# A change to a kernel

A Trainium2 kernel in raw Bass. Each change is traced through the code before it is run; then its result is given, and at the end why.

## The inputs

From the reference program:

~~~python
kernel_name = 'mk_xattn_ffn_d2_seqx_r4_6f47c1'
~~~

The reference program's inputs, by name, type and shape:

~~~text
x: float32 [16, 256, 512]
ctx_2048: float32 [16, 256, 512]
L0_xattn_Wi: float32 [1536, 16]
L0_xattn_bi: float32 [16]
L0_xattn_Wf: float32 [1536, 16]
L0_xattn_bf: float32 [16]
L0_xattn_ln_scale: float32 [512]
L0_ffn_gate_weight: float32 [32, 512]
L0_ffn_gate_up_proj: float32 [32, 384, 512]
L0_ffn_down_proj: float32 [32, 512, 192]
L0_ffn_merge_groups: int32 [32]
L0_ffn_dominant_experts: int32 [8]
L1_xattn_ssm_kernel: float32 [32, 512]
L1_xattn_D: float32 [32]
L1_ffn_gate_w: float32 [512, 7]
L1_ffn_expert_bias: float32 [7]
L1_ffn_shared_w1: float32 [1, 512, 512]
L1_ffn_shared_w2: float32 [1, 256, 512]
L1_ffn_routed_w1: float32 [7, 512, 512]
L1_ffn_routed_w2: float32 [7, 256, 512]
~~~

## The kernel

This version passes the check below. Parts that the changes do not touch are left out, as marked.

~~~python
import itertools
from contextlib import ExitStack
import concourse.bass as bass
from concourse import mybir
F32 = mybir.dt.float32
BF16 = mybir.dt.bfloat16
I32 = mybir.dt.int32
U32 = mybir.dt.uint32
F32R = mybir.dt.float32r
ALU = mybir.AluOpType
ACT = mybir.ActivationFunctionType
AX = mybir.AxisListType.X
P = 128
# ... lines 14 to 16 left out
        self.run, self.step, self.steps, self.passed = engine, step, 0, {}
    def wait_ge(self, sem, value):
        if value > self.passed.get(id(sem), 0):
            self.run.wait_ge(sem, value)
            self.passed[id(sem)] = value
# ... lines 22 to 27 left out
        self.filled, self.emptied = filled, emptied
        self.count, self.place = [0] * len(filled), {}
    def plan(self, key, bank):
        self.place[key] = (bank, self.count[bank])
        self.count[bank] += 1
    def at(self, *key):
        bank, n = self.place[key]
        return bank, self.filled[bank], self.emptied[bank], n
# ... lines 36 to 48 left out
def build_program(nc, io, shapes):
    B, S, D = shapes["x"]
    T = B * S
    KT = D // P
    NH = shapes["bi"][0]
# ... lines 54 to 56 left out
    CH, L = shapes["ssm"]
    HR = S // CH
    ER = shapes["gate_w"][1]
    FF = shapes["shared_w2"][0]
    CAP = max(1, int(1.0 * T / ER))
    TOKT = T // P
    ST = S // P
    BLK = 4
    NB = BLK * P
    EPS_LN, EPS_X = 1e-5, 1e-6
# ... lines 67 to 71 left out
    ROW = D + 8
    SPAD = -(-CAP // 8) * 8
    main = ExitStack()
    with main:
        named = {}
        def signal(name):
            if name not in named:
                named[name] = main.enter_context(nc.semaphore(name))
            return named[name]
# ... lines 81 to 84 left out
        sp = Queue(nc.sync, signal("sp_step"))
        psum = main.enter_context(nc.psum_tensor("psum", [P, 8 * BANK], F32))
        bank_t = [psum[:, i * BANK:(i + 1) * BANK] for i in range(8)]
        banks = Banks([signal(f"bank{i}_filled") for i in range(8)], [signal(f"bank{i}_emptied") for i in range(8)])
        x2_d = nc.dram_tensor("x2_scratch", [T, D], F32)
        q3_d = nc.dram_tensor("xn3_t_scratch", [D, T], F32)
        xn2_d = nc.dram_tensor("xn2_scratch", [T, D], F32)
        x3_d = nc.dram_tensor("x3_scratch", [T, D], F32)
        rows_d = nc.dram_tensor("rows_scratch", [T + P, ROW], F32)
        kpad_d = nc.dram_tensor("ssm_padded_scratch", [CH, P - 1 + L + 1], F32)
        def sbuf(ctx, name, shape, dt=F32):
            return ctx.enter_context(nc.sbuf_tensor(name, shape, dt))
        ident = sbuf(main, "ident", [P, P])
        ident_b = sbuf(main, "ident_b", [P, P], BF16)
        minus_half = sbuf(main, "minus_half", [P, 2 * NH])
        bn = sbuf(main, "bn", [P, BLK, 6])
        mv = sbuf(main, "mv", [P, BLK, 2])
        rstd = sbuf(main, "rstd", [P, BLK])
# ... lines 103 to 107 left out
        pool.run.affine_select(out=ident[:, :], in_=ident[:, :], compare_op=ALU.not_equal,
                               fill=1.0, base=0, pattern=[[-1, P]], channel_multiplier=1).then_inc(ident_made, 1)
# ... lines 110 to 114 left out
        def norm_statistics(src, n, at=0):
# ... lines 116 to 122 left out
        def norm_inverse(n, nth, at=0):
# ... lines 124 to 130 left out
        with both:
# ... lines 132 to 1060 left out
                sync_second()
# ... lines 1062 to 1067 stand in the diff
        UG = CH // 2
        N = 2 * CH
        NG_ = N // 2
        TILES = TOKT // BLK
        cc = ExitStack()
        with cc:
            def sbc(name, shape, dt=F32):
                return sbuf(cc, name, shape, dt)
# ... lines 1076 to 1079 left out
            qx = [sbc(f"qx{i}", [P, 2, KB, 16]) for i in range(2)]
# ... lines 1081 to 1097 stand in the diff
            query_loaded = [signal(f"query_loaded{i}") for i in range(2)]
# ... lines 1099 to 1106 left out
            summed = signal("terms_summed")
# ... lines 1108 to 1125 stand in the diff
                return (own_moved, 32 * r) if r < HT else (late_moved[r - HT], 0)
# ... lines 1127 to 1131 left out
            def tensor_convolution():
                for turn in turns:
                    kind, n = turn
                    old = before_of[turn]
# ... lines 1136 to 1142 stand in the diff
                        pe.wait_ge(squared, g + 1)
                        pe.wait_ge(multiplied, g + 1)
                        for o in range(KT):
                            out = bank_t[set_of[turn] * KT + o].rearrange("p (b c) -> p b c", c=64)[:, :, 0:NP_]
                            for k in range(o + 1):
# ... lines 1148 to 1158 stand in the diff
                        ins.then_inc(turned, 1)
            def scalar_convolution():
# ... lines 1161 to 1173 left out
                def copy_unit(n):
# ... lines 1175 to 1178 left out
                    act.run.copy(yx[n % 2][:, :, 0:12], y[:, :, 20:4 * HR]).then_inc(copied, 1)
                def normalise(r):
# ... lines 1181 to 1187 stand in the diff
                    kind, n = turn
                    if kind == "unit":
# ... lines 1190 to 1199 stand in the diff
                    g = n // 2
# ... lines 1201 to 1218 left out
                def add_residual(r):
# ... lines 1220 to 1223 left out
                    for j in range(BLK):
                        ins = dve.run.tensor_tensor(x[:, j, :], x[:, j, :], bank_t[set_of["tiles", r] * KT + j], ALU.add)
# ... lines 1226 to 1251 stand in the diff
            def gpsimd_convolution():
# ... lines 1253 to 1260 left out
                def crossed_terms(n):
# ... lines 1262 to 1264 left out
                    pool.wait_ge(summed, n - 1)
                    pool.run.tensor_tensor(window(terms[n % 2][:, :, :, :], 5, [[HR * HR, KB], [HR, HR], [1, 3]]),
                                           window(yx[n % 2][:, :, :], 3, [[44, KB], [4, HR], [3, 3]]),
                                           window(qx[g % 2][:, n % 2, :, :], 5, [[16, KB], [1, HR], [1, 3]]),
# ... lines 1269 to 1277 stand in the diff
                    if kind == "unit":
# ... lines 1279 to 1287 stand in the diff
                    if g >= 2:
# ... lines 1289 to 1304 left out
                def fetch_x2(r):
                    moved, count = x_moved(r)
# ... lines 1307 to 1316 stand in the diff
                    sp.wait_ge(tiles_added, r + 1)
                    sp.run.dma_start(x3p[r], xl_of[r]).then_inc(moved, 16)
                def store_rows(r):
                    sp.wait_ge(row_normalised, r + 1)
                    sp.run.dma_start(rows_p[r], rows[:, r * BLK:(r + 1) * BLK, :]).then_inc(rows_stored, 16)
# ... lines 1322 to 1326 left out
                fetch_toep(2)
# ... lines 1328 to 1333 stand in the diff
                        sp.run.dma_start(io["out"][T:T + P, :], fill[:, 0:D]).then_inc(fill_stored, 16)
# ... lines 1335 to 1343 stand in the diff
                        if p == 6:
# ... lines 1345 to 1363 left out
        with dd:
            def sbd(name, shape, dt=F32):
                return sbuf(dd, name, shape, dt)
            FT = FF // P
# ... lines 1368 to 1373 left out
            CN = TOKT // 2
# ... lines 1375 to 1382 left out
            sg = [sbd(f"sg{i}", [P, NB]) for i in range(2)]
# ... lines 1384 to 1393 stand in the diff
            before = sbd("before", [P, ER, ER])
            gt = sbd("gt", [P, 8, ER, ER])
            score = sbd("score", [P, 2, ER, CN])
# ... lines 1397 to 1412 left out
            tile_no = sbd("tile_no", [P, TOKT * 2], BF16)
# ... lines 1414 to 1418 left out
            hot_hi = [sbd(f"hot_hi{i}", [P, 3, HOT, COLS], BF16) for i in range(2)]
# ... lines 1420 to 1433 stand in the diff
            hidden_high = signal("hidden_high")
# ... lines 1435 to 1438 left out
            route_patterns = signal("route_patterns")
# ... lines 1440 to 1448 left out
            hot_scaled = signal("hot_scaled")
# ... lines 1450 to 1465 stand in the diff
            for c in range(2 * TOKT // HOT):
                links.append(([("hot", c)], [("table", c - 1)] if c else []))
# ... lines 1468 to 1488 stand in the diff
                    later += [("split", (blk + 1) * BLK + j) for j in range(BLK)]
# ... lines 1490 to 1516 left out
            order.append(("out_add", NBLK - 1, BLK - 1))
# ... lines 1518 to 1535 stand in the diff
                    banks.plan((name,), 6)
# ... lines 1537 to 1548 left out
                return w2_raw[:, i - KT, :], [w[:, i - KT, :] for w in w2s[n % 2]]
# ... lines 1550 to 1557 stand in the diff
# ... lines 1558 to 1564 left out
                for name, *at in order:
                    if name == "turn":
# ... lines 1567 to 1569 left out
                        for k in range(KT):
                            ins = pe.run.transpose(bank_t[bank][:, k * P:(k + 1) * P], rows[:, i, k * P:(k + 1) * P], ident[:, :])
# ... lines 1572 to 1586 stand in the diff
# ... lines 1587 to 1592 left out
# ... lines 1593 to 1598 stand in the diff
# ... lines 1599 to 1602 left out
                        pe.run.matmul(bank_t[bank][0:Q, 1:2], lower_m, cnt[:, 1:2], start=True, stop=True).then_inc(filled, 1)
# ... lines 1604 to 1642 left out
                    elif name == "slot_turn":
                        e, i = at
# ... lines 1645 to 1654 stand in the diff
                        for j in range(NT):
# ... lines 1656 to 1669 left out
            def scalar_late():
# ... lines 1671 to 1681 left out
                for name, *at in order:
# ... lines 1683 to 1686 left out
                    elif name == "weights":
# ... lines 1688 to 1693 left out
                        elif n > 2:
                            bank, filled, emptied, m = banks.at("routed", n - 3, NT - 1)
# ... lines 1696 to 1711 stand in the diff
                        act.run.copy(xts[blk % 2][0][:, :, j * P:(j + 1) * P], turned(i)).then_inc(split_high, 1)
# ... lines 1713 to 1737 left out
            def vector_late():
                dve.run.memset(none[:, :], 0.0)
                dve.run.memset(cand[:, :].bitcast(F32), 2.0 ** -63)
                dve.run.memset(aff_row[:, :, ER:ROW - D], 0.0)
# ... lines 1742 to 1754 stand in the diff
# ... lines 1755 to 1757 left out
                    dve.run.tensor_tensor(pr[:, 0:w], sg[f][:, 0:w], bank_t[bank][:, 0:w], ALU.mult).then_inc(emptied, 1)
# ... lines 1759 to 1773 left out
                for name, *at in order:
                    if name == "weights":
# ... lines 1776 to 1778 left out
# ... lines 1779 to 1795 stand in the diff
# ... lines 1796 to 1803 left out
                    elif name == "mask":
# ... lines 1805 to 1813 stand in the diff
                        if i:
                            decide(i - 1)
                        else:
                            bank, filled, emptied, n = banks.at("score_turn")
                            dve.wait_ge(filled, n + 1)
                            dve.run.tensor_copy(score_t[:, :], bank_t[bank][0:Q, 0:QN]).then_inc(emptied, 1)
# ... lines 1820 to 1841 left out
                    elif name == "number":
                        bank, filled, emptied, n = banks.at("place")
                        dve.wait_ge(filled, n + 1)
                        dve.run.tensor_tensor(room[:, 0:1], first_slot[:, :], bank_t[bank][0:Q, 0:1], ALU.add).then_inc(emptied, 1)
# ... lines 1846 to 1848 left out
# ... lines 1849 to 1858 stand in the diff
# ... lines 1859 to 1921 left out
                    elif name == "routed":
# ... lines 1923 to 1926 left out
# ... lines 1927 to 1933 stand in the diff
                pool.run.affine_select(out=before[:, :, :], in_=before[:, :, :], compare_op=ALU.is_gt,
                                       fill=0.0, base=0, pattern=[[1, ER], [-1, ER]], channel_multiplier=0
                                       ).then_inc(route_patterns, 1)
                for a in (same, lower):
                    pool.run.affine_select(out=a[:, :, :], in_=a[:, :, :], compare_op=ALU.is_ge, fill=0.0, base=0,
                                           pattern=[[-CN, ER], [0, CN]], channel_multiplier=1).then_inc(route_blocks, 1)
                pool.wait_ge(route_blocks, 1)
                pool.run.affine_select(out=same[:, :, :], in_=same[:, :, :], compare_op=ALU.is_ge, fill=0.0, base=CN - 1,
                                       pattern=[[CN, ER], [0, CN]], channel_multiplier=-1).then_inc(route_patterns, 1)
                pool.wait_ge(route_blocks, 2)
                pool.run.affine_select(out=lower[:, :, :], in_=lower[:, :, :], compare_op=ALU.is_gt, fill=0.0, base=0,
                                       pattern=[[CN, ER], [1, CN]], channel_multiplier=-1).then_inc(route_patterns, 1)
                exact = dict(allow_small_or_imprecise_dtypes=True)
# ... lines 1947 to 1971 stand in the diff
                        bank, filled, emptied, m = banks.at(name, e, i)
                        pool.wait_ge(emptied, m + 1)
                        if e == 0:
                            pool.wait_ge(out_stored[0], 16 * EARLY)
                            pool.wait_ge(out_stored[1], 16 * (NBLK - EARLY))
# ... lines 1977 to 1983 left out
            def sync_late():
                def load_expert(n):
                    a, c = w_order[n]
# ... lines 1987 to 1995 stand in the diff
                        load_expert(at[0] + 1)
# ... lines 1997 to 2018 stand in the diff
                    sp.wait_ge(added, 16 * ER)
# ... lines 2020 to 2025 left out
def kernel(**inputs):
# ... lines 2027 to 2030 left out
    B, S, D = a["x"].shape
    T = B * S
    NH = a["L0_xattn_bi"].shape[0]
    ctx = a["ctx_2048"].reshape(T, D)
    ctx_t = np.ascontiguousarray(ctx.T)
    CH = a["L1_xattn_ssm_kernel"].shape[0]
# ... lines 2037 to 2054 left out
    io = {k: nc.dram_tensor("in_" + k, list(v.shape), mybir.dt.from_np(v.dtype), kind="ExternalInput").ap()
          for k, v in arrays.items()}
# ... lines 2057 to 2063 left out
~~~

## The check

Each version is built for the chip and then run in the instruction-level simulator with its race detector on. The run must end, and the outputs must be finite and agree with the reference within bounds. A version can fail by a data race, a semaphore race, a deadlock, NaN or inf, wrong values, a read of memory that it has not written, or a refusal by the build. The simulator fills memory that was never written with NaN and refuses most reads of bytes that still belong to an earlier tile.

## Change 1, to the kernel above

~~~diff
--- before.py
+++ after.py
@@ -1062,6 +1062,15 @@
             nc.all_engine_barrier()
         late = main.enter_context(ExitStack())
         rows = sbuf(late, "rows", [P, TOKT, D])
+        aff_row = sbuf(late, "aff", [P, TOKT, ROW - D])
+        aff = aff_row[:, :, 0:ER]
+        gw = sbuf(late, "gw", [P, KT, ER])
+        eb = sbuf(late, "eb", [P, ER])
+        gate_loaded = signal("gate_loaded")
+        rows_stored = signal("rows_stored")
+        def by_block(a):
+            v = a.rearrange("(h s j t p) d -> h t s p j d", h=2, s=2, j=BLK, p=P)
+            return [v[r // 4, r // 2 % 2, r % 2] for r in range(TOKT // BLK)]
         HB = B // 2
         KB = KT * HB
         NP_ = HR * (HR // 2) + HR // 2
@@ -1081,17 +1090,16 @@
             yx = [sbc(f"yx{i}", [P, KB, 11 * 4]) for i in range(2)]
             terms = [sbc(f"terms{i}", [P, KB, HR, HR]) for i in range(2)]
             fill = sbc("fill", [P, ROW])
-            less_mean = sbc("less_mean", [P, BLK])
+            less_mean = [sbc(f"less_mean{i}", [P, BLK]) for i in range(2)]
+            row_rstd = [sbc(f"row_rstd{i}", [P, BLK]) for i in range(2)]
             x_own = sbc("x_own", [P, BLK, D])
             x_late = [a[:, :, :].rearrange("p n c -> p (n c)")[:, 0:BLK * D].rearrange("p (t c) -> p t c", t=BLK)
                       for a in kv]
-            x_late += [a[:, :, :, :].rearrange("p n j c -> p (n j c)").rearrange("p (t c) -> p t c", t=BLK) for a in terms]
-            HT = TILES // 2
+            HT = TILES - 2
+            READY = N // (TILES // 2)
             xl_of = [x_own[:, :, :]] * HT + x_late
             qd = q3_d[:, :].rearrange("(k p) n -> p k n", p=P)
-            x2p = x2_d[:, :].rearrange("(g t p) d -> g p t d", p=P, t=BLK)
-            rows_p = rows_d[0:T, 0:D].rearrange("(g t p) d -> g p t d", p=P, t=BLK)
-            x3p = x3_d[:, :].rearrange("(g t p) d -> g p t d", p=P, t=BLK)
+            x2p, rows_p, x3p = by_block(x2_d[:, :]), by_block(rows_d[0:T, 0:D]), by_block(x3_d[:, :])
             fill_zeroed = signal("fill_zeroed")
             fill_stored = signal("fill_stored")
             kx_loaded = [signal(f"kx_loaded{i}") for i in range(2)]
@@ -1108,18 +1116,24 @@
             turned = signal("tokens_turned")
             tiles_added = signal("tokens_added")
             own_moved = signal("x_own_loaded_then_stored")
-            late_moved = [signal(f"x_late{i}_loaded_then_stored") for i in range(HT)]
+            late_moved = [signal(f"x_late{i}_loaded_then_stored") for i in range(TILES - HT)]
             row_norm_variance = signal("row_norm_variance")
             row_norm_scale = signal("row_norm_scale")
             row_norm_inverse = signal("row_norm_inverse")
             row_normalised = signal("row_normalised")
-            rows_stored = signal("rows_stored")
+            rows_in_banks = signal("rows_in_banks")
+            rows_turned = signal("rows_turned")
+            logits_made = signal("logits_made")
+            logits_read = signal("logits_read")
             turns = []
             for n in range(N):
                 turns.append(("unit", n))
-                if n >= CH and (n - CH) % (CH // HT) == 2:
-                    turns.append(("tiles", (n - CH) // (CH // HT)))
-            turns += [("tiles", HT + r) for r in range(HT)]
+                if n >= READY and n % 8 == 2:
+                    turns.append(("tiles", (n - READY) // 8))
+                if n >= 36 and n % 8 in (6, 7) and n < 52:
+                    turns.append((("turn", "logits")[n % 8 - 6], (n - 36) // 8))
+            turns += [("turn", 2), ("turn", 3), ("logits", 2), ("tiles", 6), ("tiles", 7), ("logits", 3), ("turn", 4), ("turn", 5),
+                      ("logits", 4), ("logits", 5)]
             set_of = {turn: i % 2 for i, turn in enumerate(turns)}
             before_of = {turn: (turns[i - 2] if i >= 2 else None) for i, turn in enumerate(turns)}
             def x_moved(r):
@@ -1136,7 +1150,7 @@
                     if old and old[0] == "unit":
                         pe.wait_ge(copied, old[1] + 1)
                     elif old:
-                        pe.wait_ge(tiles_added, old[1] + 1)
+                        pe.wait_ge({"tiles": tiles_added, "turn": rows_turned, "logits": logits_read}[old[0]], old[1] + 1)
                     if kind == "unit":
                         g, w = n // 2, toep[n % 3]
                         pe.wait_ge(toep_loaded[n % 3], 16 * (n // 3 + 1))
@@ -1148,11 +1162,27 @@
                                 pairs = kv[g % 2][:, n % 2 * KB + k * HB:n % 2 * KB + (k + 1) * HB, :]
                                 ins = pe.run.matmul(out, w[:, (o - k) * P:(o - k + 1) * P], pairs, start=(k == 0), stop=(k == o))
                         ins.then_inc(convolved, 1)
+                    elif kind == "turn":
+                        pe.wait_ge(row_normalised, n + 1)
+                        for j in range(BLK):
+                            for k in range(KT):
+                                ins = pe.run.transpose(bank_t[set_of[turn] * KT + j][:, k * P:(k + 1) * P],
+                                                       rows[:, n * BLK + j, k * P:(k + 1) * P], ident[:, :])
+                        ins.then_inc(rows_in_banks, 1)
+                    elif kind == "logits":
+                        pe.wait_ge(rows_turned, n + 1)
+                        pe.wait_ge(gate_loaded, 32)
+                        for j in range(BLK):
+                            for k in range(KT):
+                                ins = pe.run.matmul(bank_t[set_of[turn] * KT][:, j * ER:(j + 1) * ER],
+                                                    rows[:, n * BLK + j, k * P:(k + 1) * P], gw[:, k, :],
+                                                    start=(k == 0), stop=(k == KT - 1))
+                        ins.then_inc(logits_made, 1)
                     else:
-                        half, r = n // HT, n % HT
-                        pe.wait_ge(summed, CH * (half + 1))
+                        half = n // (TILES // 2)
+                        pe.wait_ge(summed, READY * (n // 2 + 1))
                         for j in range(BLK):
-                            c = (r * BLK + j) * P
+                            c = (n % 2 * BLK + j) * S + n // 2 % 2 * P
                             for k in range(KT):
                                 ins = pe.run.transpose(bank_t[set_of[turn] * KT + j][:, k * P:(k + 1) * P],
                                                        q_half[half][:, k, c:c + P], ident[:, :])
@@ -1181,7 +1211,7 @@
                     act.wait_ge(row_norm_inverse, r + 1)
                     for j in range(BLK):
                         ins = act.run.activation(rows[:, r * BLK + j, :], xl_of[r][:, j, :], ACT.Identity,
-                                                 bias=less_mean[:, j:j + 1], scale=rstd[:, j:j + 1])
+                                                 bias=less_mean[r % 2][:, j:j + 1], scale=row_rstd[r % 2][:, j:j + 1])
                     ins.then_inc(row_normalised, 1)
                 prepare(0)
                 for turn in turns:
@@ -1190,10 +1220,16 @@
                         if n % 2 == 0 and n // 2 + 1 < NG_:
                             prepare(n // 2 + 1)
                         copy_unit(n)
-                        if n >= CH and (n - CH) % (CH // HT) == 5:
-                            normalise((n - CH) // (CH // HT))
-                    elif n >= HT:
-                        normalise(n)
+                        if n >= READY and n % 8 == 5:
+                            normalise((n - READY) // 8)
+                    elif kind == "turn":
+                        act.wait_ge(rows_in_banks, n + 1)
+                        act.wait_ge(rows_stored, 16 * (n + 1))
+                        for j in range(BLK):
+                            ins = act.run.copy(rows[:, n * BLK + j, :], bank_t[set_of[turn] * KT + j])
+                        ins.then_inc(rows_turned, 1)
+                for r in range(HT, TILES):
+                    normalise(r)
             def vector_convolution():
                 dve.run.memset(fill[:, :], 0.0).then_inc(fill_zeroed, 1)
                 def near_terms(n):
@@ -1226,26 +1262,32 @@
                     ins.then_inc(tiles_added, 1)
                 def statistics(r):
                     dve.wait_ge(tiles_added, r + 1)
-                    dve.wait_ge(row_normalised, r)
+                    dve.wait_ge(row_normalised, r - 1)
                     for j in range(BLK):
                         ins = dve.run.bn_stats(bn[:, j, :], xl_of[r][:, j, :])
                     dve.settle(ins)
                     for j in range(BLK):
                         ins = dve.run.bn_aggr(mv[:, j, :], bn[:, j, :])
                     dve.settle(ins)
-                    dve.run.tensor_scalar(less_mean[:, :], mv[:, :, 0], -1.0, None, ALU.mult)
-                    dve.run.tensor_scalar(rstd[:, :], mv[:, :, 1], EPS_LN, None, ALU.add).then_inc(row_norm_variance, 1)
+                    dve.run.tensor_scalar(less_mean[r % 2][:, :], mv[:, :, 0], -1.0, None, ALU.mult)
+                    dve.run.tensor_scalar(row_rstd[r % 2][:, :], mv[:, :, 1], EPS_LN, None, ALU.add).then_inc(row_norm_variance, 1)
                 for turn in turns:
                     kind, n = turn
                     if kind == "unit":
                         near_terms(n)
                         if n > 0:
                             sum_terms(n - 1)
-                        if n >= CH and (n - CH) % (CH // HT) == 3:
-                            statistics((n - CH) // (CH // HT))
+                        if n >= READY and n % 8 == 3:
+                            statistics((n - READY) // 8)
                         if n == N - 1:
                             sum_terms(n)
-                    else:
+                    elif kind == "logits":
+                        dve.wait_ge(logits_made, n + 1)
+                        dve.wait_ge(gate_loaded, 32)
+                        dve.run.tensor_tensor(aff[:, n * BLK:(n + 1) * BLK, :],
+                                              bank_t[set_of[turn] * KT][:, 0:BLK * ER].rearrange("p (t n) -> p t n", n=ER),
+                                              eb[:, :].unsqueeze(1).broadcast_to([P, BLK, ER]), ALU.add).then_inc(logits_read, 1)
+                    elif kind == "tiles":
                         add_residual(n)
                         if n >= HT:
                             statistics(n)
@@ -1269,9 +1311,9 @@
                                            ALU.mult).then_inc(crossed, 1)
                 def inverse(r):
                     pool.wait_ge(row_norm_variance, r + 1)
-                    pool.run.tensor_tensor(rstd[:, :], rstd[:, :], minus_half[:, 0:BLK], ALU.pow).then_inc(row_norm_scale, 1)
+                    pool.run.tensor_tensor(row_rstd[r % 2][:, :], row_rstd[r % 2][:, :], minus_half[:, 0:BLK], ALU.pow).then_inc(row_norm_scale, 1)
                     pool.wait_ge(row_norm_scale, r + 1)
-                    pool.run.tensor_tensor(less_mean[:, :], less_mean[:, :], rstd[:, :], ALU.mult).then_inc(row_norm_inverse, 1)
+                    pool.run.tensor_tensor(less_mean[r % 2][:, :], less_mean[r % 2][:, :], row_rstd[r % 2][:, :], ALU.mult).then_inc(row_norm_inverse, 1)
                 pair_products(0)
                 for turn in turns:
                     kind, n = turn
@@ -1279,9 +1321,9 @@
                         if n % 2 == 0 and n // 2 + 1 < NG_:
                             pair_products(n // 2 + 1)
                         crossed_terms(n)
-                        if n >= CH and (n - CH) % (CH // HT) == 4:
-                            inverse((n - CH) // (CH // HT))
-                    elif n >= HT:
+                        if n >= READY and n % 8 == 4:
+                            inverse((n - READY) // 8)
+                    elif kind == "tiles" and n >= HT:
                         inverse(n)
             def sync_convolution():
                 def fetch_pairs(g):
@@ -1307,10 +1349,8 @@
                     if 0 < r < HT:
                         sp.wait_ge(moved, count)
                         sp.wait_ge(row_normalised, r)
-                    elif HT <= r < HT + 2:
+                    elif r >= HT:
                         sp.wait_ge(convolved, N)
-                    elif r >= HT + 2:
-                        sp.wait_ge(summed, N)
                     sp.run.dma_start(xl_of[r], x2p[r]).then_inc(moved, 16)
                 def store_x3(r):
                     moved, count = x_moved(r)
@@ -1328,6 +1368,9 @@
                 for n in range(N):
                     if n == 4:
                         fetch_queries(1)
+                        sp.run.dma_start(gw[:, :, :], io["gate_w"].rearrange("(k p) n -> p k n", p=P)).then_inc(gate_loaded, 16)
+                        sp.run.dma_start(eb[:, :], io["expert_bias"].rearrange("(a n) -> a n", a=1).broadcast_to([P, ER])
+                                         ).then_inc(gate_loaded, 16)
                     if n == 8:
                         sp.wait_ge(fill_zeroed, 1)
                         sp.run.dma_start(rows_d[T:T + P, :], fill[:, :]).then_inc(fill_stored, 16)
@@ -1335,9 +1378,9 @@
                     if n % 2 == 0 and n // 2 + 2 < NG_:
                         fetch_pairs(n // 2 + 2)
                     fetch_toep(n + 3)
-                    if n >= CH - 1:
-                        m, p = divmod(n - CH, CH // HT)
-                        if p == CH // HT - 1 and m + 1 < HT:
+                    if n >= READY - 1:
+                        m, p = divmod(n - READY, 8)
+                        if p == 7 and m + 1 < HT:
                             fetch_x2(m + 1)
                         if p == 4:
                             store_x3(m)
@@ -1384,10 +1427,6 @@
             pr = sbd("pr", [P, NB])
             hidden_t = [sbd(f"hidden_{c}", [P, FT, SPAD], F32R) for c in "hl"]
             xts = [[sbd(f"xt{i}_{c}", [P, KT, SPAD], F32R) for c in "hl"] for i in range(2)]
-            gw = sbd("gw", [P, KT, ER])
-            eb = sbd("eb", [P, ER])
-            aff_row = sbd("aff", [P, TOKT, ROW - D])
-            aff = aff_row[:, :, 0:ER]
             rank = sbd("rank", [P, TOKT, ER])
             mask = sbd("mask", [P, TOKT, ER])
             tmp = sbd("tmp", [P, TOKT, ER])
@@ -1420,14 +1459,14 @@
             found = sbd("found", [P, 3, COLS])
             ids = sbd("ids", [P, COLS], I32)
             flat_rows = rows[:, :, :].rearrange("p t d -> p (t d)")
-            xg = [flat_rows[:, i * ROW:(i + 1) * ROW] for i in range(2 * NT)]
-            yg = [rows[:, 3 * BLK + i, :] for i in range(NT)]
+            SETS = 3
+            xg = [flat_rows[:, i * ROW:(i + 1) * ROW] for i in range(SETS * NT)]
+            yg = [rows[:, 4 * BLK + i, :] for i in range(NT)]
             same_m = same[:, :, :].rearrange("q e c -> q (e c)")
             lower_m = lower[:, :, :].rearrange("q e c -> q (e c)")
             w_order = [(io["shared_w1"], io["shared_w2"])] + [(io["routed_w1"][e], io["routed_w2"][e]) for e in range(ER)]
-            x3b = x3_d[:, :].rearrange("(g t p) d -> g p t d", p=P, t=BLK)
-            outb = io["out"][0:T, :].rearrange("(g t p) d -> g p t d", p=P, t=BLK)
-            gate_loaded = signal("gate_loaded")
+            x3b, outb, affb = by_block(x3_d[:, :]), by_block(io["out"][0:T, :]), by_block(rows_d[0:T, D:ROW])
+            SEEN = (NBLK - 2) * BLK
             expert_loaded = signal("expert_weights_loaded")
             expert_high = signal("expert_weight_high")
             expert_low = signal("expert_weight_low")
@@ -1450,16 +1489,16 @@
             table_part = signal("table_part")
             ids_ready = signal("ids_ready")
             x3_loaded = [signal(f"x3_loaded{i}") for i in range(2)]
-            EARLY = 5
+            EARLY = 6
             out_stored = [signal("out_stored_early"), signal("out_stored_late")]
-            slots_loaded = [signal(f"slots_loaded{i}") for i in range(2)]
+            slots_loaded = [signal(f"slots_loaded{i}") for i in range(SETS)]
             slots_high = signal("slots_high")
             out_added = [signal(f"out_added{i}") for i in range(NT)]
             def rows_of(i):
                 return min(P, SPAD - i * P)
             def turned(i):
                 return rows[:, i, :].rearrange("p (k n) -> p k n", k=KT)
-            links = [([("affinity", 1), ("rank", 2)], []), ([("rank", 3), ("mask",)], [("score_turn",)])]
+            links = [([("affinity", 1), ("rank", SEEN // 8)], []), ([("mask",)], [("score_turn",)])]
             links += [([("count", i)], [("total", i)]) for i in range(len(BITS))]
             links += [([("final",)], [("final_total",)]), ([("choose",)], [("place",)]), ([("number",)], [("slots_turn",)]),
                       ([("slots",)], [])]
@@ -1468,21 +1507,16 @@
             links.append(([], [("table", 2 * TOKT // HOT - 1)]))
             links.append(([("ids",)] + [("gather", e, i) for e in range(2) for i in range(NT)], []))
             links = iter(links)
-            order = [("turn", i) for i in range(BLK)]
-            for blk in range(NBLK):
-                for j in range(BLK):
-                    i = blk * BLK + j
-                    if i + BLK < TOKT:
-                        order.append(("turn", i + BLK))
-                    order.append(("logits", i))
-                    if blk in (5, 6):
-                        order.append(("split", i - 5 * BLK))
-                if 0 < blk <= PIECES:
-                    order.append(("weights", 0, blk - 1))
-                if blk == 3:
-                    order.append(("affinity", 0))
-                if blk in (4, 5):
-                    order.append(("rank", blk - 4))
+            order = [("turn", SEEN + i) for i in range(BLK)] + [("affinity", 0)]
+            for j in range(2 * BLK):
+                i = SEEN + j
+                if i + BLK < TOKT:
+                    order.append(("turn", i + BLK))
+                order.append(("logits", i))
+                if j < PIECES:
+                    order.append(("weights", 0, j))
+                order.append(("split", j))
+            order += [("rank", c) for c in range(SEEN // 8)]
             for blk in range(NBLK):
                 later = []
                 if 0 < blk < NBLK - 1:
@@ -1518,18 +1552,18 @@
             for e in range(ER):
                 turns_ = [("slot_turn", e + 1, i) for i in range(NT)] if e + 1 < ER else []
                 weights_ = [("weights", e + 2, i) for i in range(PIECES)] if e + 2 <= ER else []
+                if e + 2 < ER:
+                    order += [("gather", e + 2, i) for i in range(NT)]
                 for part in range(4):
                     order.append(("expert", e, part // 2, part % 2))
                     order += turns_[part:part + (2 if part == 3 else 1)]
                     order += weights_[(0, 1, 3, 4)[part]:(1, 3, 4, 6)[part]]
                 order += [("routed", e, i) for i in range(NT)]
-                if e + 2 < ER:
-                    order += [("gather", e + 2, i) for i in range(NT)]
             for name, *at in order:
                 if name == "turn":
                     banks.plan((name, *at), 4 + at[0] % 2)
-                elif name == "logits" and at[0] % (TOKT // 2) == 0:
-                    banks.plan((name, at[0] // (TOKT // 2)), 7 - at[0] // (TOKT // 2))
+                elif name == "logits" and at[0] == SEEN:
+                    banks.plan((name,), 6)
                 elif name in ("score_turn", "total", "final_total", "place", "slots_turn"):
                     banks.plan((name, *at), 7)
                 elif name == "table" and at[0] == 0:
@@ -1550,8 +1584,6 @@
             def call_of(e, c):
                 return NBLK + 2 * e + c
             def tensor_late():
-                pe.wait_ge(route_patterns, 9)
-                pe.wait_ge(gate_loaded, 32)
                 def hidden_product(call, n, f, half_, ks, c0, w, xt):
                     bank, filled, emptied, m = banks.at("hidden", call, f, half_)
                     pe.wait_ge(expert_low, (n + 1) * PIECES)
@@ -1572,15 +1604,15 @@
                         ins.then_inc(filled, 1)
                     elif name == "logits":
                         i = at[0]
-                        half, j = divmod(i, TOKT // 2)
+                        j = i - SEEN
                         bank, filled, emptied, n = banks.at("turn", i)
                         pe.wait_ge(emptied, n + 1)
-                        bank, filled, emptied, n = banks.at(name, half)
+                        bank, filled, emptied, n = banks.at(name)
                         pe.wait_ge(emptied, n)
                         for k in range(KT):
                             ins = pe.run.matmul(bank_t[bank][:, j * ER:(j + 1) * ER], turned(i)[:, k, :], gw[:, k, :],
                                                 start=(k == 0), stop=(k == KT - 1))
-                        if j == TOKT // 2 - 1:
+                        if i == TOKT - 1:
                             ins.then_inc(filled, 1)
                     elif name == "score_turn":
                         bank, filled, emptied, n = banks.at(name)
@@ -1593,6 +1625,7 @@
                     elif name == "total":
                         bank, filled, emptied, n = banks.at(name, *at)
                         pe.wait_ge(emptied, n)
+                        pe.wait_ge(route_patterns, 12)
                         pe.wait_ge(counted, at[0] + 1)
                         pe.run.matmul(bank_t[bank][0:Q, 0:1], same_m, cnt[:, 0:1], start=True, stop=True).then_inc(filled, 1)
                     elif name == "final_total":
@@ -1645,10 +1678,10 @@
                         n = rows_of(i)
                         bank, filled, emptied, m = banks.at(name, e, i)
                         pe.wait_ge(emptied, m)
-                        pe.wait_ge(slots_loaded[e % 2], 16 * NT * (e // 2 + 1))
+                        pe.wait_ge(slots_loaded[e % SETS], 16 * NT * (e // SETS + 1))
                         for k in range(KT):
                             ins = pe.run.transpose(bank_t[bank][:, k * P:k * P + n],
-                                                   xg[e % 2 * NT + i][0:n, k * P:(k + 1) * P], ident[0:n, 0:n])
+                                                   xg[e % SETS * NT + i][0:n, k * P:(k + 1) * P], ident[0:n, 0:n])
                         ins.then_inc(filled, 1)
                     elif name == "expert":
                         e, c, f = at
@@ -1696,16 +1729,17 @@
                             act.wait_ge(filled, m + 1)
                         act.run.copy(parts[0], src).then_inc(expert_high, 1)
                     elif name == "affinity":
-                        half = at[0]
-                        a = aff[:, half * TOKT // 2:(half + 1) * TOKT // 2, :]
-                        bank, filled, emptied, n = banks.at("logits", half)
-                        act.wait_ge(emptied, n + 1)
+                        a = aff[:, SEEN:TOKT, :] if at[0] else aff[:, 0:SEEN, :]
+                        if at[0]:
+                            bank, filled, emptied, n = banks.at("logits")
+                            act.wait_ge(emptied, n + 1)
                         act.run.activation(a, a, ACT.Exp, scale=-1.0).then_inc(affinity_exp, 1)
                     elif name == "split":
                         i = at[0]
                         blk, j = i // BLK, i % BLK
-                        bank, filled, emptied, n = banks.at("turn", i)
-                        act.wait_ge(emptied, n + 1)
+                        if i >= SEEN:
+                            bank, filled, emptied, n = banks.at("turn", i)
+                            act.wait_ge(emptied, n + 1)
                         if blk >= 2:
                             bank, filled, emptied, m = banks.at("hidden", blk - 2, FT - 1, 0)
                             act.wait_ge(filled, m + 1)
@@ -1742,13 +1776,12 @@
                 dve.run.memset(before[:, :, :], 1.0)
                 dve.run.memset(same[:, :, :], 1.0)
                 dve.run.memset(lower[:, :, :], 1.0).then_inc(route_zeroed, 1)
-                dve.wait_ge(route_patterns, 9)
+                dve.wait_ge(route_patterns, 12)
                 quotient = refused
                 dve.settle(dve.run.tensor_scalar(quotient[:, :], room[:, 0:1].bitcast(I32), CN.bit_length() - 1, None,
                                                  ALU.arith_shift_right))
                 dve.settle(dve.run.tensor_copy(first_slot[:, :], quotient[:, :]))
                 dve.settle(dve.run.tensor_scalar(first_slot[:, :], first_slot[:, :], float(NT * P), float(P - 1), ALU.mult, ALU.add))
-                dve.wait_ge(gate_loaded, 32)
                 def product_dve(call, f, w):
                     bank, filled, emptied, m = banks.at("hidden", call, f, 1)
                     dve.wait_ge(emptied, m + 1)
@@ -1779,17 +1812,17 @@
                         dve.wait_ge(expert_high, n * PIECES + i + 1)
                         dve.run.tensor_tensor(parts[1], src, parts[0].bitcast(F32), ALU.subtract).then_inc(expert_low, 1)
                     elif name == "affinity":
-                        half = at[0]
-                        a = aff[:, half * TOKT // 2:(half + 1) * TOKT // 2, :]
-                        bank, filled, emptied, n = banks.at("logits", half)
-                        dve.wait_ge(filled, n + 1)
-                        dve.run.tensor_tensor(a, bank_t[bank][:, 0:N7 // 2].rearrange("p (t n) -> p t n", n=ER),
-                                              eb[:, :].unsqueeze(1).broadcast_to([P, TOKT // 2, ER]), ALU.add
-                                              ).then_inc(emptied, 1)
-                        dve.wait_ge(affinity_exp, half + 1)
+                        a = aff[:, SEEN:TOKT, :] if at[0] else aff[:, 0:SEEN, :]
+                        if at[0]:
+                            bank, filled, emptied, n = banks.at("logits")
+                            dve.wait_ge(filled, n + 1)
+                            dve.run.tensor_tensor(a, bank_t[bank][:, 0:(TOKT - SEEN) * ER].rearrange("p (t n) -> p t n", n=ER),
+                                                  eb[:, :].unsqueeze(1).broadcast_to([P, TOKT - SEEN, ER]), ALU.add
+                                                  ).then_inc(emptied, 1)
+                        dve.wait_ge(affinity_exp, at[0] + 1)
                         dve.settle(dve.run.tensor_scalar(a, a, 1.0, None, ALU.add))
                         dve.run.reciprocal(a, a).then_inc(affinity_done, 1)
-                        dve.wait_ge(affinity_done, half + 1)
+                        dve.wait_ge(affinity_done, at[0] + 1)
                     elif name == "rank":
                         c = 8 * at[0]
                         full = [P, 8, ER, ER]
@@ -1805,9 +1838,11 @@
                         dve.settle(dve.run.tensor_tensor(rank[:, :, :], rank[:, :, :], tmp[:, :, :], ALU.add))
                         dve.settle(dve.run.tensor_scalar(mask[:, :, :], rank[:, :, :], 1.5, None, ALU.is_lt))
                         dve.settle(dve.run.tensor_tensor(tmp[:, :, :], aff[:, :, :], mask[:, :, :], ALU.mult))
-                        for g in range(2):
-                            ins = dve.run.scalar_tensor_tensor(score[:, g, :, :].rearrange("p e c -> p c e"), mask[:, g:TOKT:2, :],
-                                                               -1.0, tmp[:, g:TOKT:2, :], ALU.add, ALU.add)
+                        for q in range(4):
+                            own = slice(8 * q, 8 * (q + 1))
+                            ins = dve.run.scalar_tensor_tensor(
+                                score[:, q % 2, :, 8 * (q // 2):8 * (q // 2 + 1)].rearrange("p e c -> p c e"), mask[:, own, :],
+                                -1.0, tmp[:, own, :], ALU.add, ALU.add)
                         ins.then_inc(scored_all, 1)
                     elif name == "count":
                         i = at[0]
@@ -1849,10 +1884,9 @@
                     elif name == "slots":
                         bank, filled, emptied, n = banks.at("slots_turn")
                         dve.wait_ge(filled, n + 1)
-                        taken = tmp[:, :, :].rearrange("p (c g) e -> p g e c", g=2)
-                        for g in range(2):
-                            ins = dve.run.tensor_copy(taken[:, g, :, :],
-                                                      bank_t[bank][:, g * Q:(g + 1) * Q].rearrange("p (e c) -> p e c", e=ER))
+                        for q in range(4):
+                            given = bank_t[bank][:, q % 2 * Q:(q % 2 + 1) * Q].rearrange("p (e c) -> p c e", e=ER)
+                            ins = dve.run.tensor_copy(tmp[:, 8 * q:8 * (q + 1), :], given[:, 8 * (q // 2):8 * (q // 2 + 1), :])
                         ins.then_inc(emptied, 1)
                         dve.wait_ge(emptied, n + 1)
                         for c in range(2):
@@ -1927,7 +1961,7 @@
                         dve.wait_ge(out_added[i], 16 * e)
                         if e == 0:
                             dve.wait_ge(out_stored[0], 16 * EARLY)
-                        dve.run.tensor_scalar(yg[i][0:n, :], bank_t[bank][0:n, :], xg[e % 2 * NT + i][0:n, D + e:D + e + 1], None,
+                        dve.run.tensor_scalar(yg[i][0:n, :], bank_t[bank][0:n, :], xg[e % SETS * NT + i][0:n, D + e:D + e + 1], None,
                                               ALU.mult).then_inc(emptied, 1)
             def gpsimd_late():
                 pool.wait_ge(route_zeroed, 1)
@@ -1947,25 +1981,26 @@
                 pool.run.iota(room[:, 0:1].bitcast(I32), pattern=[[0, 1]], base=0, channel_multiplier=1).then_inc(route_patterns, 1)
                 pool.run.iota(row_no[:, :], pattern=[[0, 1]], base=0, channel_multiplier=1, **exact).then_inc(route_patterns, 1)
                 pool.run.iota(spare[:, :], pattern=[[0, 1]], base=T, channel_multiplier=1, **exact).then_inc(route_patterns, 1)
-                pool.run.iota(tile_no[:, :], pattern=[[1, TOKT], [0, 2]], base=0, channel_multiplier=0, **exact
-                              ).then_inc(route_patterns, 1)
+                for q in range(4):
+                    pool.run.iota(tile_no[:, 16 * q:16 * (q + 1)], pattern=[[2, 8], [0, 2]], base=16 * (q // 2) + q % 2,
+                                  channel_multiplier=0, **exact).then_inc(route_patterns, 1)
                 pool.run.iota(col_lo[:, :], pattern=[[1, P]], base=0, channel_multiplier=0, **exact).then_inc(route_patterns, 1)
                 pool.run.iota(col_hi[:, :], pattern=[[1, COLS]], base=1, channel_multiplier=0, **exact).then_inc(route_patterns, 1)
                 for name, *at in order:
                     if name == "gather":
                         e, i = at
                         n = rows_of(i)
-                        if e >= 2:
-                            bank, filled, emptied, m = banks.at("routed", e - 2, i)
+                        if e >= SETS:
+                            bank, filled, emptied, m = banks.at("routed", e - SETS, i)
                             pool.wait_ge(emptied, m + 1)
                         else:
                             pool.wait_ge(ids_ready, 1)
-                            pool.wait_ge(affinity_stored, 16)
+                            pool.wait_ge(affinity_stored, 16 * NBLK)
                             pool.wait_ge(out_stored[0], 16 * EARLY)
                         pool.run.indirect_dma_start(
-                            out=xg[e % 2 * NT + i][0:n, :], out_offset=None, in_=rows_d[:, :],
+                            out=xg[e % SETS * NT + i][0:n, :], out_offset=None, in_=rows_d[:, :],
                             in_offset=bass.IndirectOffsetOnAxis(ap=ids[0:n, e * NT + i:e * NT + i + 1].bitcast(U32), axis=0),
-                            bounds_check=T + P - 1, oob_is_err=True).then_inc(slots_loaded[e % 2], 16)
+                            bounds_check=T + P - 1, oob_is_err=True).then_inc(slots_loaded[e % SETS], 16)
                     elif name == "routed":
                         e, i = at
                         n = rows_of(i)
@@ -1987,9 +2022,6 @@
                     sp.wait_ge(expert_low, n * PIECES)
                     sp.run.dma_start(w1_raw[:, :, :], a.rearrange("(k p) n -> p k n", p=P)).then_inc(expert_loaded, 16)
                     sp.run.dma_start(w2_raw[:, :, :], c.rearrange("(k p) n -> p k n", p=P)).then_inc(expert_loaded, 16)
-                sp.run.dma_start(gw[:, :, :], io["gate_w"].rearrange("(k p) n -> p k n", p=P)).then_inc(gate_loaded, 16)
-                sp.run.dma_start(eb[:, :], io["expert_bias"].rearrange("(a n) -> a n", a=1).broadcast_to([P, ER])
-                                 ).then_inc(gate_loaded, 16)
                 load_expert(0)
                 for name, *at in order:
                     if name == "weights" and at[1] == PIECES - 1 and at[0] + 1 <= ER:
@@ -1997,22 +2029,22 @@
                     elif name == "split" and at[0] % BLK == BLK - 1:
                         blk = at[0] // BLK
                         sp.wait_ge(split_low, (blk + 1) * BLK)
-                        bank, filled, emptied, n = banks.at("logits", blk // (NBLK // 2))
+                        bank, filled, emptied, n = banks.at("logits")
                         sp.wait_ge(filled, n + 1)
                         sp.wait_ge(x3_loaded[blk % 2], 16 * (blk // 2))
                         sp.run.dma_start(rows[:, blk * BLK:(blk + 1) * BLK, :], x3b[blk]).then_inc(x3_loaded[blk % 2], 16)
                     elif name == "mask":
                         sp.wait_ge(route_zeroed, 1)
                         sp.wait_ge(affinity_done, 2)
-                        sp.run.dma_start(rows_d[0:T, D:ROW].rearrange("(t p) n -> p t n", p=P), aff_row[:, :, :]
-                                         ).then_inc(affinity_stored, 16)
+                        for r in range(NBLK):
+                            sp.run.dma_start(affb[r], aff_row[:, r * BLK:(r + 1) * BLK, :]).then_inc(affinity_stored, 16)
                     elif name == "out_add" and at[1] == BLK - 1:
                         blk = at[0]
                         for j in range(BLK):
                             bank, filled, emptied, n = banks.at("out", blk, j)
                             sp.wait_ge(emptied, n + 1)
                         sp.run.dma_start(outb[blk], rows[:, blk * BLK:(blk + 1) * BLK, :]).then_inc(out_stored[blk // EARLY], 16)
-                sp.wait_ge(affinity_stored, 16)
+                sp.wait_ge(affinity_stored, 16 * NBLK)
                 for i in range(2):
                     sp.wait_ge(out_stored[i], 16 * (EARLY, NBLK - EARLY)[i])
                 for added in out_added:
~~~

### Trace

1. The diff in order:
 - `aff_row`, `gw`, `eb`, `gate_loaded`, `rows_stored` move into the `late` scope; `by_block` regroups token tiles.
 - `less_mean` and `row_rstd` become pairs; `x_late` uses `kv` only; `HT = TILES - 2`; `READY` is added.
 - New semaphores `rows_in_banks`, `rows_turned`, `logits_made`, `logits_read`; new turns "turn" and "logits".
 - The tensor queue gains transposes and gate matmuls; tiles get a new wait and new columns `c`.
 - The scalar queue gains a copy over `rows` after `rows_stored`; `normalise` of the last two moves to the end.
 - The vector queue gains a logits add into `aff`; gpsimd's `inverse` uses the pairs; the sync queue gets a new cadence and gate loads.
 - Late phase: `SETS = 3`, `yg` moved, `EARLY = 6`, `SEEN`, new order, 12 route patterns, score and slot layout by `q`, affinity stored in blocks.

2. Sizes. The last tiles entry of the turn list is ("tiles", 7), so TILES = 8, TOKT = 32 and HT = 6. A cadence of 8 units over six tiles fits N = 64 and READY = 16. `KT + j` with BLK = 4 fits KT = 4 and D = 512. Tiles 0 to 5 follow units 18, 26, 34, 42, 50, 58. Turn 0 follows unit 38, logits 0 unit 39, turn 1 unit 46, logits 1 unit 47; the rest come after unit 63.

3. Is the token order consistent? Block r = 4h + 2t + s, row index 16h + 8t + 4s + j, original tile 16h + 8s + 2j + t. The iota for q = 2h + t gives base 16h + t plus 2u with u = 4s + j: the same number. The score column 8h + u with plane t equals the old tile // 2 and tile % 2. Column `c` = (4s + j)*S + t*P also agrees. Closed.

4. Are the tile waits early? `READY * (n // 2 + 1)` gives 16, 16, 32, 32, 48, 48, 64, 64. Vector runs `sum_terms(n - 1)` at unit n, so tile 0 after unit 18 finds 16, and tile 4 after unit 50 has 48 available. No cycle. The lines showing which positions a unit covers are left out; 16 channels times HR = 8 positions give one 128-row tile, which is consistent.

5. Do the paired statistics hold? `statistics(r)` writes slot r % 2, last read by `normalise(r - 2)`, and waits `row_normalised` at r - 1, which means r - 1 normalisations finished. The gpsimd `inverse` runs in r order behind `row_norm_variance`. Statistics 7 waits for 6, supplied by `normalise(5)` at unit 61. Normalise 6 and 7 follow all scalar turns, and no turn needs them. Closed.

6. Bank reuse at the tail: turn 2, turn 3, logits 2, tiles 6, tiles 7, logits 3, turn 4, turn 5, logits 4, logits 5. Each waits on the entry two before: turn 2 and turn 3 on `copied` for units 62 and 63, the rest through the dictionary of `tiles_added`, `rows_turned`, `logits_read`. Logits 3 needs tiles 6 added, whose x2 fetch waits `convolved` N; that is met after unit 63. Turn 5 needs logits 3 read, behind `statistics(7)`. No cycle. The four gate groups in one bank run one after another, so a later `start` clears bits only of finished groups, as the Trainium skill's PSUM page requires.

7. Who protects `rows` from the scalar overwrite? Scalar does `act.wait_ge(rows_stored, 16 * (n + 1))`, then copies transposed data into `rows` block n. The stores are `sp.wait_ge(row_normalised, r + 1)` and `sp.run.dma_start(rows_p[r], ...).then_inc(rows_stored, 16)`. All eight share one semaphore.

8. Can more than one store be in flight at the wait? Scalar runs `normalise(0)` at unit 21, `normalise(1)` at 29, `normalise(2)` at 37, all before turn 0's wait after unit 38. So stores 0, 1 and 2 may all be issued by then. The question is whether something makes store 0 finish before store 1 starts. `store_rows` is printed whole and waits only on `row_normalised`. `fetch_x2` waits on `moved` (the x_own load and x3 store) and `row_normalised`. Neither names `rows_stored`. No printed line waits on `rows_stored` between store 0 and store 1.

9. What does the value 16 then mean? The Trainium skill's DMA page says up to sixteen engines each add one, that completion is not FIFO per issuing engine, and that two DMAs in flight on one semaphore can fill the count before the earlier has landed. So increments of store 1 or 2 could meet the wait for 16 meant for store 0, while store 0 still reads `rows` block 0, if nothing orders the stores. The same question arises for turn 1 at 32, with stores 2 and 3 possibly issued, and for turn 2 at 48, with stores 3, 4 and 5. Turn 5 at 96 is exact: stores 6 and 7 need normalise 6 and 7, which follow it on the scalar queue.

10. Neighbouring semaphores for comparison: `own_moved` is waited between load and store, `x3_loaded` is split per slot, `gate_loaded` is waited at its total 32, `affinity_stored` at 16 * NBLK. These are exact. `rows_stored` is waited at partial totals after later stores on it may have been issued. The point stays open.

11. Remaining places. Route patterns: the single iota becomes four, 9 + 3 = 12, and waits ask 12. Gathers for e ≥ 3 wait on `routed` of e - 3, which owned the same set of three. `xg` precedes `yg` at block 4, and both lie within the six blocks covered by `EARLY`. `rank` 0 to 2 come first, then 3 with affinity 1. Late logits use one bank from tile 24 onward, 8 * ER columns. `aff` columns 0 to 24 are written in the convolution phase by logits 0 to 5 and read by the late `Exp`; the boundary between the phases is left out. Extra space in the convolution phase is near 1 KiB per partition.

12. Weighing. Layout, counts and deadlock checks close. The one open point is the shared `rows_stored` at partial waits: in ordinary timing store 0 is long finished by unit 38, so values would be right, but no wait on `rows_stored` itself orders the increments. A race detector should report it as a wait that different increments can meet, ahead of any wrong value. The remaining doubt is whether the detector orders stores from one queue.

Verdict before the run: it fails with a semaphore race (chance of passing: 29 in 100).

### Result

The version passed the check. It also gave the right result on a Trainium2 chip.

## Why change 1 passed

A near version deadlocked:

~~~text
DeadlockException: Deadlock detected!
simulate(): machine quiescent with 19 timeline(s) still parked — deadlock:
  core 0 I-19611: parked on SemWait { wait: SyncWait { sync_type: semaphore, id: 213, ant_name: Some("logits_read"), wait_mode: sem_ge_imm, wait_value: Some(4), wait_reg: None }, receive_overhead_ns: 12 }
  core 0 I-20107: parked on SemWait { wait: SyncWait { sync_type: semaphore, id: 210, ant_name: Some("rows_in_banks"), wait_mode: sem_ge_imm, wait_value: Some(6), wait_reg: None }, receive_overhead_ns: 4 }
[cut]
~~~

From that version to this one:

~~~diff
--- before.py
+++ after.py
@@ -1091,5 +1091,6 @@
             terms = [sbc(f"terms{i}", [P, KB, HR, HR]) for i in range(2)]
             fill = sbc("fill", [P, ROW])
-            less_mean = sbc("less_mean", [P, BLK])
+            less_mean = [sbc(f"less_mean{i}", [P, BLK]) for i in range(2)]
+            row_rstd = [sbc(f"row_rstd{i}", [P, BLK]) for i in range(2)]
             x_own = sbc("x_own", [P, BLK, D])
             x_late = [a[:, :, :].rearrange("p n c -> p (n c)")[:, 0:BLK * D].rearrange("p (t c) -> p t c", t=BLK)
@@ -1211,5 +1212,5 @@
                     for j in range(BLK):
                         ins = act.run.activation(rows[:, r * BLK + j, :], xl_of[r][:, j, :], ACT.Identity,
-                                                 bias=less_mean[:, j:j + 1], scale=rstd[:, j:j + 1])
+                                                 bias=less_mean[r % 2][:, j:j + 1], scale=row_rstd[r % 2][:, j:j + 1])
                     ins.then_inc(row_normalised, 1)
                 prepare(0)
@@ -1262,5 +1263,5 @@
                 def statistics(r):
                     dve.wait_ge(tiles_added, r + 1)
-                    dve.wait_ge(row_normalised, r)
+                    dve.wait_ge(row_normalised, r - 1)
                     for j in range(BLK):
                         ins = dve.run.bn_stats(bn[:, j, :], xl_of[r][:, j, :])
@@ -1269,6 +1270,6 @@
                         ins = dve.run.bn_aggr(mv[:, j, :], bn[:, j, :])
                     dve.settle(ins)
-                    dve.run.tensor_scalar(less_mean[:, :], mv[:, :, 0], -1.0, None, ALU.mult)
-                    dve.run.tensor_scalar(rstd[:, :], mv[:, :, 1], EPS_LN, None, ALU.add).then_inc(row_norm_variance, 1)
+                    dve.run.tensor_scalar(less_mean[r % 2][:, :], mv[:, :, 0], -1.0, None, ALU.mult)
+                    dve.run.tensor_scalar(row_rstd[r % 2][:, :], mv[:, :, 1], EPS_LN, None, ALU.add).then_inc(row_norm_variance, 1)
                 for turn in turns:
                     kind, n = turn
@@ -1311,7 +1312,7 @@
                 def inverse(r):
                     pool.wait_ge(row_norm_variance, r + 1)
-                    pool.run.tensor_tensor(rstd[:, :], rstd[:, :], minus_half[:, 0:BLK], ALU.pow).then_inc(row_norm_scale, 1)
+                    pool.run.tensor_tensor(row_rstd[r % 2][:, :], row_rstd[r % 2][:, :], minus_half[:, 0:BLK], ALU.pow).then_inc(row_norm_scale, 1)
                     pool.wait_ge(row_norm_scale, r + 1)
-                    pool.run.tensor_tensor(less_mean[:, :], less_mean[:, :], rstd[:, :], ALU.mult).then_inc(row_norm_inverse, 1)
+                    pool.run.tensor_tensor(less_mean[r % 2][:, :], less_mean[r % 2][:, :], row_rstd[r % 2][:, :], ALU.mult).then_inc(row_norm_inverse, 1)
                 pair_products(0)
                 for turn in turns:
~~~

The easiest place to break is the tail: before its last two logits the list runs `("tiles", 6), ("tiles", 7), ("logits", 3), ("turn", 4), ("turn", 5)`, and scalar runs `normalise(6)` only after its last turn copy. The near version had `dve.wait_ge(row_normalised, r)`. There `statistics(7)` waits for 7, hence for `normalise(6)`. Scalar is held before that by turn 5, at `rows_in_banks` 6. Tensor must issue turn 5 first, and waits for the entry two earlier, logits 3, at `logits_read` 4. Vector raises that only after `statistics(7)`. The cycle is closed.

The message shows two of its edges: I-19611 parked on `logits_read` 4, likely the tensor queue, and I-20107 on `rows_in_banks` 6, likely scalar. The third wait, on `row_normalised`, is not in the printed part.

`dve.wait_ge(row_normalised, r - 1)` asks only 6, which `normalise(5)` supplies at unit 61. The early wait is sound because of the pairs: `statistics(7)` writes `less_mean[1]` and `row_rstd[1]`, last read by `normalise(5)`, while `normalise(6)` reads slot 0. Single buffers with `r - 1` would lose that protection (not run). The deciding rule comes from the code: each queue follows program order, and no wait may depend on work behind it.

The trace in hindsight. Step 12 and the verdict went wrong as a forecast. They expected the detector to report `act.wait_ge(rows_stored, 16 * (n + 1))` with several stores on one semaphore; step 9 had left open whether anything orders the stores. The DMA page supports the hazard where nothing orders the stores: completion is not FIFO per issuing engine, and a later DMA can fill the count. But the page describes the chip, not what the detector reports, and step 12 itself left open whether stores of one queue count as ordered. The code does order these stores: `fetch_x2(r + 1)` follows `store_rows(r)` on the sync queue, and `store_rows(r + 1)` waits on `row_normalised`, which follows that load's arrival, up to store 5; stores 6 and 7 follow scalar's last wait on `rows_stored`. The gap is long: `normalise(0)` runs at unit 21 and turn 0 follows unit 38. Neither that gap nor the chip run alone proves that an early count cannot occur; the order through the x2 loads does.

Steps 5 and 6 traced the real risk correctly, naming `normalise(5)` at unit 61 and turn 5 needing logits 3 behind `statistics(7)`, yet did not try the stricter wait. Step 11's "columns 0 to 24" should read `0:SEEN`, tiles 0 to 23.

To carry over. When work on one queue moves behind its last turns, follow each wait that needs that work through the other queues, and check that a wait loosened to break the cycle has a second buffer behind it. A shared DMA semaphore waited at a partial total with several transfers in flight is a chip hazard by the DMA page where nothing orders the transfers; before forecasting a race, look for a chain that orders them, such as a later transfer on the same queue and the same engines whose full count is waited for.
